# A change to a kernel

A Trainium2 kernel in Tile for eight cores. Each change is traced through the code before it is run; then its result is given, and at the end why.

## The inputs

From the reference program:

~~~python
kernel_name = 'mk_adaln_d1_jaxref_r4_076eb0'
~~~

The reference program's inputs, by name, type and shape, before any split over the cores:

~~~text
L0_attn_hidden_states: bfloat16 [2, 1024, 1024]
L0_attn_Wqkv: bfloat16 [3072, 1024]
L0_attn_q_ln_w: bfloat16 [1024]
L0_attn_q_ln_b: bfloat16 [1024]
L0_attn_k_ln_w: bfloat16 [1024]
L0_attn_k_ln_b: bfloat16 [1024]
L0_attn_Wout: bfloat16 [1024, 1024]
L0_ffn_Wg: bfloat16 [2752, 1024]
L0_ffn_Wu: bfloat16 [2752, 1024]
L0_ffn_Wd: bfloat16 [1024, 2752]
L0_ffn_ag: bfloat16 [2752]
L0_ffn_au: bfloat16 [2752]
L0_ffn_ad: bfloat16 [1024]
L0_c: bfloat16 [2, 1024]
L0_wmod: bfloat16 [1024, 6144]
~~~

## The kernel

This version passes the check below. Parts that the changes do not touch are left out, as marked.

~~~python
import numpy as np
import ml_dtypes
from concourse import mybir
import concourse.bass as bass
from concourse.libnrt import PhysicalAddress, logical_to_physical_core_id
from concourse.kernels.custom_comms.operand import DstId, remote_transfer
BF = mybir.dt.bfloat16
F32 = mybir.dt.float32
I32 = mybir.dt.int32
AF = mybir.ActivationFunctionType
ALU = mybir.AluOpType
AX = mybir.AxisListType
ET = mybir.EngineType
G8 = [list(range(8))]
NARM = 512
EPS = 1e-5
SCALE = 32 ** -0.5
MAX_NORM4 = 78.0 ** 2 * 32
def input_shard_spec():
    q4 = ("core_b", "hbm")
    return {
        "L0_attn_hidden_states": ("core_a", None, None),
# ... lines 23 to 25 left out
        "L0_attn_k_ln_b": (q4,),
        "L0_ffn_Wg": (q4, None),
        "L0_ffn_Wu": (q4, None),
        "L0_ffn_Wd": (None, q4),
        "L0_ffn_ag": (q4,),
        "L0_ffn_au": (q4,),
        "L0_wmod": (None, ("core_a", "core_b", "hbm")),
    }
def send(tc, cc, sem, writes, arrivals=None, acquire=()):
    for arm in tc.SwitchCoreId([ET.Pool], n=NARM):
        me = arm.logical % 8
        base = arm.logical - me
        tr = []
        for (r, mask, src, dst) in writes(me):
            pa = PhysicalAddress.from_phys(logical_to_physical_core_id(base + r, arm.node_id_4))
            tr.append(remote_transfer(dst_ids=[DstId(rid=pa.rid, pnc=pa.pnc)], dma_engine_mask=mask,
                                      remote_sem=sem.sem, src=src, dst=dst))
        if tr:
            cc.remote_dma_fused(tr)
        elif arrivals is None:
            cc.wait_entry_barrier(synchronizes=[])
        if arrivals is not None and arrivals(me):
            cc.wait_inc(sem, arrivals(me), acquire=list(acquire))
def alibi_tables():
    bf = ml_dtypes.bfloat16
    pos = np.arange(1024).reshape(8, 128)
    tab = np.zeros((4, 128, 8, 8, 5), dtype=bf)
    for r in range(4):
        for h in range(8):
            slope = 2.0 ** (-(r * 8 + h + 1) * 0.25)
            v = (np.float32(slope) * pos.astype(np.float32)).astype(np.float32)
            hi = v.astype(bf)
            mid = (v - hi.astype(np.float32)).astype(bf)
            lo = (v - hi.astype(np.float32) - mid.astype(np.float32)).astype(bf)
            for n, a in enumerate((hi, mid, lo, np.ones_like(hi), (-v).astype(bf))):
                tab[r, :, :, h, n] = a.T
    return tab.reshape(4, 128, 320)
def kernel(tc, ins, outs):
    nc = tc.nc
    x_d = ins["L0_attn_hidden_states"]
    wqkv_d = ins["L0_attn_Wqkv"]
    wout_d = ins["L0_attn_Wout"]
    wg_d, wu_d, wd_d = ins["L0_ffn_Wg"], ins["L0_ffn_Wu"], ins["L0_ffn_Wd"]
    bf = ml_dtypes.bfloat16
    ident_d = nc.inline_tensor(np.eye(128).astype(bf), name="ident_tab")
    ii = np.arange(128)
    cmask_d = nc.inline_tensor(np.where(ii[None, :] > ii[:, None], -1e30, 0.0).astype(bf), name="cmask_tab")
    alibi_d = nc.inline_tensor(alibi_tables(), name="alibi_tab")
    r4 = nc.sync.snap(nc.sync.partition_id() % 4)
    vb = nc.vector.snap(nc.vector.partition_id() // 4)
    with tc.tile_pool(name="sb", bufs=1) as sb, \
            tc.tile_pool(name="ps", bufs=1, space=bass.MemoryType.PSUM) as ps, \
            tc.tile_pool(name="dr", bufs=1, space=bass.MemoryType.DRAM) as dr:
        def tp_tile(shape, dt):
            return ps.tile(shape, dt, tag="tp", bufs=2, name="tp")
        def mm_tile():
            return ps.tile([128, 1024], F32, tag="mm", bufs=2, name="mm")
        def rsqrt(v, n, tag):
            y = sb.tile([128, n], F32, tag=tag + "y", name="nwy")
            t = sb.tile([128, n], F32, tag=tag + "t", name="nwt")
            nc.vector.tensor_scalar(v, v, EPS, None, ALU.add)
            nc.vector.tensor_scalar(t[:].bitcast(I32), v.bitcast(I32), 1, None, ALU.logical_shift_right)
            nc.vector.tensor_scalar(y[:].bitcast(I32), t[:].bitcast(I32), -1.0, float(0x5F3759DF), ALU.mult, ALU.add)
            nc.vector.tensor_scalar(v, v, -0.5, None, ALU.mult)
            for _ in range(2):
                nc.vector.tensor_tensor(t[:], y[:], y[:], ALU.mult)
                nc.vector.tensor_tensor(t[:], t[:], v, ALU.mult)
                nc.vector.scalar_tensor_tensor(y[:], t[:], 1.5, y[:], ALU.add, ALU.mult)
            return y
        V = sb.tile([128, 128], BF, name="V")
        nc.vector.memset(V[:], 0.0)
        nc.vector.memset(V[64:96, :], 1.0)
        ident = sb.tile([128, 128], BF, name="ident")
        cmask = sb.tile([128, 128], BF, name="cmask")
        identf = sb.tile([128, 128], F32, name="identf")
        alibi = sb.tile([128, 8, 8, 5], BF, name="alibi")
        cv = sb.tile([16, 128], BF, name="cv")
        nc.scalar.dma_start(out=cv[:], in_=ins["L0_c"].rearrange("b (k p) -> (b k) p", p=128))
        nc.scalar.dma_start(out=ident[:], in_=ident_d[:, :])
        wm = sb.tile([128, 8, 768], BF, tag="wm", name="wm")
        wm_v = ins["L0_wmod"].rearrange("(k p) n -> p k n", p=128)
        for k in range(0, 8, 2):
            nc.sync.dma_start(out=wm[:, k:k + 2, :], in_=wm_v[:, k:k + 2, :])
        x = sb.tile([128, 8, 1024], BF, tag="x", name="x")
        x_v = x_d[0].rearrange("(t p) d -> p t d", p=128)
        wq = sb.tile([128, 6, 1024], BF, tag="wq", name="wq")
        def load_x(t):
            nc.sync.dma_start(out=x[:, t:t + 2, :], in_=x_v[:, t:t + 2, :])
        nc.scalar.dma_start(out=x[:, 0:2, :], in_=x_v[:, 0:2, :])
        def load_wq(m):
            nc.sync.dma_start(out=wq[:, 2 * m:2 * m + 2, :],
                              in_=wqkv_d[bass.ds(r4 * 256 + m * 1024, 256), :].rearrange("(a p) d -> p a d", p=128))
        def hold(dst, src):
            nc.scalar.copy(dst, src)
        load_wq(0)
        qa = sb.tile([128, 8, 8, 64], BF, tag="qa", name="qa")
        ka = sb.tile([128, 8, 8, 64], BF, tag="ka", name="ka")
        va = sb.tile([128, 8, 8, 33], BF, tag="va", name="va")
        kz = [sb.tile([128, 2, 1024], BF, tag=f"kz{i}", name="kz") for i in range(2)]
        nc.gpsimd.memset(qa[:], 0.0)
        nc.gpsimd.memset(ka[:], 0.0)
        nc.gpsimd.memset(qa[:, :, :, 32:35], 1.0)
        nc.gpsimd.memset(va[:, :, :, 32:33], 1.0)
        for i in range(2):
            nc.gpsimd.memset(kz[i][64:128, 0, :], 0.0)
            nc.gpsimd.memset(kz[i][0:64, 1, :], 0.0)
        with tc.manual_schedule(engines={ET.SP}):
            tcv = tp_tile([128, 16], BF)
            nc.tensor.transpose(tcv[:], cv[:], ident[0:16, 0:16])
            cs = sb.tile([128, 16], BF, name="cs")
            nc.scalar.activation(cs[:], tcv[:], AF.Silu)
            cs_v = cs[:].rearrange("p (b k) -> p k b", b=2)
            mp = tp_tile([128, 12], F32)
            for k in range(8):
                for j in range(6):
                    nc.tensor.matmul(mp[:, 2 * j:2 * j + 2], wm[:, k, j * 128:(j + 1) * 128], cs_v[:, k, :],
                                     start=(k == 0 and j == 0), stop=(k == 7), skip_group_check=True)
            mods = sb.tile([128, 12], F32, name="mods")
            nc.scalar.copy(mods[:], mp[:])
            hold(wq[0:1, 2, 0:1], mods[0:1, 0:1])
            load_wq(1)
            for t in (2, 4, 6):
                load_x(t)
            nc.sync.dma_start(out=alibi[:].rearrange("p a b c -> p (a b c)"), in_=alibi_d[bass.ds(r4, 1), :, :].rearrange("r p f -> (r p) f"))
            nc.sync.dma_start(out=cmask[:], in_=cmask_d[:, :])
            nc.sync.dma_start(out=V[16:24, :], in_=ins["L0_ffn_ad"].rearrange("(k p) -> k p", p=128))
            for row, key in ((24, "L0_ffn_ag"), (29, "L0_ffn_au")):
                nc.sync.dma_start(out=V[row:row + 5, :], in_=ins[key][0:640].rearrange("(k p) -> k p", p=128))
            nc.sync.dma_start(out=V[34:35, 0:48], in_=ins["L0_ffn_au"][640:688].rearrange("(k p) -> k p", k=1))
            nc.sync.dma_start(out=V[34:35, 64:112], in_=ins["L0_ffn_ag"][640:688].rearrange("(k p) -> k p", k=1))
            for row, key in ((64, "L0_attn_q_ln_w"), (68, "L0_attn_k_ln_w"), (96, "L0_attn_q_ln_b"), (100, "L0_attn_k_ln_b")):
                nc.sync.dma_start(out=V[row:row + 4, :].rearrange("r (h d) -> r h d", h=2)[:, :, 0:32],
                                    in_=ins[key].rearrange("(r h d) -> r h d", h=2, d=32))
            modr = sb.tile([128, 8, 12], F32, name="modr")
            with tc.collective(replica_groups=G8, shared_outs=[modr[:]], sems=1) as cc:
                inc = cc.remote_dma_broadcast_einops(modr[:], mods[:], remote_sem=cc.sems[0], repeat="R p f -> S p R f")
                cc.wait_inc(cc.sems[0], inc, acquire=[modr[:]])
            xn = sb.tile([128, 8, 1024], BF, tag="xn", name="xn")
            wqT = sb.tile([128, 8, 768], BF, tag="wqT", name="wqT")
            hT = sb.tile([128, 8, 1024], BF, tag="big", name="hT")
            def ln1(t0, n):
                st = sb.tile([128, 4, 2, 6], F32, tag="st1", bufs=2, name="st1")
                mv = sb.tile([128, 4, 2], F32, tag="mv1", bufs=2, name="mv1")
                var = sb.tile([128, 4], F32, tag="var1", bufs=2, name="var1")
                for i in range(n):
                    for u in range(2):
                        nc.vector.bn_stats(st[:, i, u, :], x[:, t0 + i, u * 512:(u + 1) * 512])
                    nc.vector.bn_aggr(mv[:, i, :], st[:, i, :, :].rearrange("p a b -> p (a b)"))
                nc.vector.tensor_copy(var[:, 0:n], mv[:, 0:n, 1])
                rs = rsqrt(var[:, 0:n], n, f"ln1{t0}")
                for i in range(n):
                    nc.vector.tensor_scalar(xn[:, t0 + i, :], x[:, t0 + i, :], mv[:, i, 0:1], rs[:, i:i + 1], ALU.subtract, ALU.mult)
            last_hT = [None]
            last_st = [None]
            def make_hT(t0):
                for c in range(0, 8, 4):
                    th = tp_tile([128, 4, 2, 128], BF)
                    for i in range(4):
                        for t in range(2):
                            nc.tensor.transpose(th[:, i, t, :], xn[:, t0 + t, (c + i) * 128:(c + i + 1) * 128], ident[:])
                    for i in range(4):
                        src, dst = th[:, i].rearrange("p a b -> p (a b)"), hT[:, c + i, t0 * 128:(t0 + 2) * 128]
                        if t0 == 0 and i % 2:
                            last_hT[0] = nc.vector.tensor_scalar(dst, src, sc1[:, c + i:c + i + 1], mod[:, c + i:c + i + 1], ALU.mult, ALU.add)
                        else:
                            nc.scalar.activation(dst, src, AF.Identity, bias=mod[:, c + i:c + i + 1], scale=sc1[:, c + i:c + i + 1])
            qk = sb.tile([128, 8, 512], BF, tag="qk", name="qk")
            str_ = sb.tile([128, 2, 4, 16], F32, name="str_")
            stq = sb.tile([128, 8, 2, 2], F32, name="stq")
            def qk_mm(t):
                pq = mm_tile()
                for c in range(8):
                    nc.tensor.matmul(pq[:, 0:512], hT[:, c, t * 128:(t + 1) * 128], wqT[:, c, 0:512],
                                     start=(c == 0), stop=(c == 7))
                nc.scalar.copy(qk[:, t, :], pq[:, 0:512])
                nc.vector.tensor_scalar(qk[:, t, :], qk[:, t, :], 8.0, -8.0, ALU.min, ALU.max)
                bs = sb.tile([128, 2, 6], F32, tag="bsq", bufs=2, name="bsq")
                for a in range(2):
                    nc.vector.bn_stats(bs[:, a, :], qk[:, t, a * 256:(a + 1) * 256])
                    last_st[0] = nc.vector.bn_aggr(stq[:, t, a, :], bs[:, a, :])
            def exchange_stats(hf):
                with tc.collective(replica_groups=G8, shared_outs=[str_[:, hf]], sems=1, alternate_barrier_sems=True) as cc:
                    send(tc, cc, cc.sems[0], lambda me: [
                        (me // 4 * 4 + j, 0xF << (4 * j), stq[:, 4 * hf:4 * hf + 4].rearrange("p a b c -> p (a b c)"),
                         str_[:, hf, me % 4, :]) for j in range(4)])
                    cc.wait_inc(cc.sems[0], 16, acquire=[str_[:, hf]])
            def v_mm(t):
                pv = mm_tile()
                for c in range(8):
                    nc.tensor.matmul(pv[:, 0:256], hT[:, c, t * 128:(t + 1) * 128], wqT[:, c, 512:768],
                                     start=(c == 0), stop=(c == 7))
                nc.scalar.copy(va[:, t, :, 0:32], pv[:, 0:256].rearrange("p (h d) -> p h d", h=8))
                nc.vector.tensor_scalar(va[:, t, :, 0:32], va[:, t, :, 0:32], 8.0, -8.0, ALU.min, ALU.max)
            n2 = sb.tile([128, 2, 2], F32, name="n2")
            def qk_norm(hf):
                sv = str_[:, hf].rearrange("p r (a s) -> p r a s", s=2)
                mean = sb.tile([128, 8], F32, tag="mean", bufs=2, name="mean")
                ex2 = sb.tile([128, 4, 8], F32, tag="ex2", bufs=2, name="ex2")
                vv = sb.tile([128, 8], F32, tag="vv", bufs=2, name="vv")
                m2 = sb.tile([128, 8], F32, tag="m2", bufs=2, name="m2")
                nc.vector.tensor_tensor(ex2[:], sv[:, :, :, 0], sv[:, :, :, 0], ALU.mult)
                nc.vector.tensor_tensor(ex2[:], ex2[:], sv[:, :, :, 1], ALU.add)
                nc.vector.tensor_reduce(vv[:], ex2[:].rearrange("p r a -> p a r"), AX.X, ALU.add)
                nc.vector.tensor_reduce(mean[:], sv[:, :, :, 0].rearrange("p r a -> p a r"), AX.X, ALU.add)
                nc.vector.tensor_scalar(mean[:], mean[:], 0.25, None, ALU.mult)
                nc.vector.tensor_tensor(m2[:], mean[:], mean[:], ALU.mult)
                nc.vector.scalar_tensor_tensor(vv[:], vv[:], 0.25, m2[:], ALU.mult, ALU.subtract)
                nc.vector.tensor_scalar(vv[:], vv[:], 0.0, None, ALU.max)
                rq = rsqrt(vv[:], 8, f"lnqk{hf}")
                hm = sb.tile([128, 8], F32, tag="hm", bufs=2, name="hm")
                loc = stq[:, 4 * hf:4 * hf + 4].rearrange("p t a s -> p (t a) s")
                nc.vector.tensor_tensor(hm[:], loc[:, :, 0], mean[:], ALU.subtract)
                nc.vector.tensor_tensor(hm[:], hm[:], hm[:], ALU.mult)
                nc.vector.tensor_tensor(hm[:], hm[:], loc[:, :, 1], ALU.add)
                nc.vector.tensor_tensor(hm[:], hm[:], rq[:], ALU.mult)
                nc.vector.tensor_tensor(hm[:], hm[:], rq[:], ALU.mult)
                nc.vector.tensor_reduce(n2[:, hf, :], hm[:].rearrange("p (t a) -> p a t", a=2), AX.X, ALU.max)
                flag = score_flag() if hf else None
                nmr = sb.tile([128, 8], F32, tag="nmr", bufs=2, name="nmr")
                nc.vector.scalar_tensor_tensor(nmr[:], mean[:], -1.0, rq[:], ALU.mult, ALU.mult)
                for i in range(4):
                    t = 4 * hf + i
                    heads = lambda a: qk[:, t, a * 256:(a + 1) * 256].rearrange("p (h d) -> p h d", h=8)
                    nc.vector.tensor_scalar(qa[:, t, :, 0:32], heads(0), mean[:, 2 * i:2 * i + 1], rq[:, 2 * i:2 * i + 1],
                                            ALU.subtract, ALU.mult)
                    nc.scalar.activation(ka[:, t, :, 0:32], heads(1), AF.Identity, bias=nmr[:, 2 * i + 1:2 * i + 2],
                                         scale=rq[:, 2 * i + 1:2 * i + 2])
                return flag
            def score_flag():
                nm = sb.tile([128, 2], F32, name="nm")
                nc.vector.tensor_tensor(nm[:], n2[:, 0, :], n2[:, 1, :], ALU.max)
                nc.vector.tensor_tensor(nm[:], nm[:], coef[:, 0, :], ALU.mult)
                nb = sb.tile([128, 2], BF, name="nb")
                nc.vector.tensor_tensor(nb[:], nm[:], bterm[:], ALU.add)
                tf = tp_tile([1, 2, 128], BF)
                for a in range(2):
                    nc.tensor.transpose(tf[0:1, a, :], nb[:, a:a + 1], ident[:])
                fm = sb.tile([1, 2], F32, name="fm")
                nc.vector.tensor_reduce(fm[:], tf[0:1], AX.X, ALU.max)
                flag = sb.tile([1, 1], I32, name="flag")
                nc.vector.tensor_scalar(flag[:], fm[:, 0:1], fm[:, 1:2], MAX_NORM4, ALU.mult, ALU.is_gt)
                return flag
            def wq_tr(m):
                tq = tp_tile([128, 8, 128], BF)
                for c in range(8):
                    nc.tensor.transpose(tq[:, c, :], wq[:, m, c * 128:(c + 1) * 128], ident[:])
                nc.scalar.copy(wqT[:, :, m * 128:(m + 1) * 128], tq[:])
            wgT = sb.tile([128, 8, 688], BF, name="wgT")
            wuT = sb.tile([128, 8, 688], BF, name="wuT")
            nc.sync.dma_start_transpose(out=wqT[:, :, 512:768], in_=wqkv_d[bass.ds(r4 * 256 + 2048, 256), :])
            nc.sync.dma_start_transpose(out=wgT[:], in_=wg_d[:, :])
            nc.sync.dma_start_transpose(out=wuT[:], in_=wu_d[:, :])
            ln1(0, 2)
            wq_tr(0)
            wq_tr(1)
            mod = sb.tile([128, 48], F32, name="mod")
            nc.vector.tensor_copy(mod[:], modr[:].rearrange("p r (j b) -> p (r j) b", b=2)[:, :, bass.ds(vb, 1)].rearrange("p a b -> p (a b)"))
            sc1 = sb.tile([128, 16], F32, name="sc1")
            sc1_ins = nc.vector.tensor_scalar(sc1[:, 0:8], mod[:, 8:16], 1.0, None, ALU.add)
            nc.vector.tensor_scalar(sc1[:, 8:16], mod[:, 32:40], 1.0, None, ALU.add)
            make_hT(0)
            wq_tr(2)
            wq_tr(3)
            with tc.issue_after(sc1_ins.ins):
                ln1(2, 2)
            qk_mm(0)
            make_hT(2)
            with tc.issue_after(last_hT[0].ins):
                ln1(4, 2)
            qk_mm(1)
            make_hT(4)
            qk_mm(2)
            with tc.issue_after(last_hT[0].ins):
                ln1(6, 2)
            qk_mm(3)
            exchange_stats(0)
            make_hT(6)
            qk_mm(4)
            tv = tp_tile([128, 128], BF)
            nc.tensor.transpose(tv[:], V[:], ident[:])
            Vt = sb.tile([128, 128], F32, name="Vt")
            nc.vector.tensor_copy(Vt[:], tv[:])
            gab = sb.tile([128, 16], F32, name="gab")
            gtmp = sb.tile([128, 16], F32, name="gtmp")
            for o, c0 in ((0, 16), (8, 40)):
                sgn, m = gtmp[:, o:o + 8], mod[:, c0:c0 + 8]
                nc.vector.tensor_scalar(sgn, m, 0.0, 2.0, ALU.is_ge, ALU.mult)
                nc.vector.tensor_scalar(sgn, sgn, -1.0, None, ALU.add)
                nc.vector.scalar_tensor_tensor(gab[:, o:o + 8], m, -1.0, m, ALU.mult, ALU.max)
                nc.vector.scalar_tensor_tensor(gab[:, o:o + 8], gab[:, o:o + 8], 0.25, sgn, ALU.max, ALU.mult)
            nc.vector.tensor_tensor(gab[:, 8:16], gab[:, 8:16], Vt[:, 16:24], ALU.mult)
            lnq = sb.tile([128, 2, 2, 4], F32, name="lnq")
            for a in range(2):
                for w in range(2):
                    src = Vt[:, (64 if w == 0 else 96) + 4 * a:(64 if w == 0 else 96) + 4 * a + 4]
                    nc.vector.tensor_copy(lnq[:, a, w, :], src)
            for q0 in (0, 64):
                nc.vector.tensor_scalar(lnq[q0:q0 + 32, 0, :, :], lnq[q0:q0 + 32, 0, :, :], SCALE, None, ALU.mult)
            wb2 = sb.tile([128, 2, 2, 4], F32, name="wb2")
            for w, c0 in ((0, 64), (1, 96)):
                nc.vector.tensor_tensor(wb2[:, w, :, :].rearrange("p a b -> p (a b)"), Vt[:, c0:c0 + 8], Vt[:, c0:c0 + 8], ALU.mult)
            wbm = sb.tile([128, 4], BF, name="wbm")
# ... lines 328 to 330 left out
            wbt = sb.tile([4, 1], F32, name="wbt")
            nc.vector.tensor_reduce(wbt[:], tb[0:4, :], AX.X, ALU.max)
            wbd = sb.tile([4, 4], BF, name="wbd")
            nc.vector.tensor_scalar(wbd[:], ident[0:4, 0:4], wbt[:, 0:1], None, ALU.mult)
            ones4 = sb.tile([4, 128], BF, name="ones4")
            nc.vector.memset(ones4[:], 1.0)
            tb2 = tp_tile([128, 4], F32)
            nc.tensor.matmul(tb2[:], ones4[:], wbd[:], start=True, stop=True)
            coef = sb.tile([128, 2, 2], F32, name="coef")
            bterm = sb.tile([128, 2], F32, name="bterm")
            nc.vector.tensor_scalar(coef[:, 1, :], tb2[:, 2:4], 1e30, 1.0, ALU.mult, ALU.min)
            nc.vector.tensor_scalar(bterm[:], tb2[:, 2:4], 64.0 * 1.02, None, ALU.mult)
            nc.vector.tensor_scalar(coef[:, 0, :], tb2[:, 0:2], 256.0 * 1.02, None, ALU.mult)
            nc.vector.scalar_tensor_tensor(coef[:, 0, :], coef[:, 1, :], 1.0, coef[:, 0, :], ALU.add, ALU.mult)
            qk_mm(5)
            nc.gpsimd.tensor_copy(identf[:], ident[:])
            nc.gpsimd.tensor_copy(ka[:, :, :, 32:36], alibi[:, :, :, 0:4])
            nc.gpsimd.tensor_copy(qa[:, :, :, 35:36], alibi[:, :, :, 4:5])
            qk_mm(6)
            qk_norm(0)
            qk_mm(7)
            exchange_stats(1)
            flag = qk_norm(1)
            for t in range(8):
                v_mm(t)
            qTs = [sb.tile([128, 1024], BF, tag=f"qT{i}", name="qT") for i in range(2)]
            def head_transpose(a, p, act=False):
                src = (qa, ka)[a]
                tt = tp_tile([128, 8, 128], BF)
                for t in range(8):
                    nc.tensor.transpose(tt[:, t, :], src[:, t, 2 * p:2 * p + 2, :].rearrange("p h d -> p (h d)"), ident[:])
                tv_ = tt[:].rearrange("p a b -> p (a b)")
                if a == 0:
                    nc.vector.tensor_scalar(qTs[p % 2][:], tv_, lnq[:, a, 0, p:p + 1], lnq[:, a, 1, p:p + 1], ALU.mult, ALU.add)
                else:
                    for hh in range(2):
                        rw = slice(64 * hh, 64 * hh + 64)
                        if act and hh:
                            nc.scalar.activation(kz[0][rw, hh, :], tv_[rw], AF.Identity, bias=lnq[rw, a, 1, p:p + 1],
                                                 scale=lnq[rw, a, 0, p:p + 1])
                        else:
                            nc.vector.tensor_scalar(kz[p % 2][rw, hh, :], tv_[rw], lnq[rw, a, 0, p:p + 1], lnq[rw, a, 1, p:p + 1],
                                                    ALU.mult, ALU.add)
# ... lines 374 to 388 left out
            oR = sb.tile([128, 4, 2, 256], BF, name="oR")
            osb = sb.tile([128, 8, 256], BF, tag="osb", name="osb")
# ... lines 391 to 393 left out
            with tc.If(unsafe > 0, preferred_fallthrough_block=False):
# ... lines 395 to 399 left out
                head_transpose(0, 0)
            def s_mm(p, pt, hh, j, q0, c0, n):
                d0 = c0
                while n > 0:
                    w = min(n, 512 - c0 % 512)
                    nc.tensor.matmul(pt[:, c0:c0 + w], kz[p % 2][:, hh, j * 128:(j + 1) * 128], qTs[p % 2][:, q0:q0 + w],
                                     start=True, stop=True, skip_group_check=True)
                    c0, q0, n = c0 + w, q0 + w, n - w
                nc.tensor.matmul(pt[:, d0:d0 + 128], cmask[:], ident[:], start=False, stop=True, skip_group_check=True)
            def scores(u):
                p, parts = u
                pt = mm_tile()
                for (hh, j, c0, n) in parts:
                    s_mm(p, pt, hh, j, 128 * j, c0, n)
                pr = sb.tile([128, 1024], BF, tag="pr", bufs=4, name="pr")
                nc.scalar.activation(pr[:], pt[:], AF.Exp)
                return pr
            av = {}
            def apply_v(u, pr):
                p, parts = u
                for (hh, j, c0, n) in parts:
                    first = (p, hh) not in av
                    if first:
                        av[p, hh] = ps.tile([128, 8, 33], F32, tag="av", bufs=2, name="av")
                    for i in range(j, 8):
                        o = c0 + (i - j) * 128
                        nc.tensor.matmul(av[p, hh][:, i, :], pr[:, o:o + 128], va[:, j, 2 * p + hh, :],
                                         start=first, stop=True, skip_group_check=True)
                        first = False
            def normalize(p):
                for hh in range(2):
                    h = 2 * p + hh
                    rec = sb.tile([128, 8], F32, tag="rec", bufs=2, name="rec")
                    nc.vector.reciprocal(rec[:], av[p, hh][:, :, 32])
                    nc.vector.tensor_tensor(osb[:, :, h * 32:(h + 1) * 32], av[p, hh][:, :, 0:32],
                                            rec[:].unsqueeze(2).to_broadcast([128, 8, 32]), ALU.mult)
            def send_o(c):
                to = tp_tile([128, 8, 128], BF)
                for t in range(8):
                    nc.tensor.transpose(to[:, t, :], osb[:, t, c * 128:(c + 1) * 128], ident[:])
                oT = sb.tile([128, 1024], BF, tag="oT", bufs=2, name="oT")
                nc.vector.tensor_copy(oT[:], to[:].rearrange("p a b -> p (a b)"))
                with tc.collective(replica_groups=G8, shared_outs=[oR[:]], sems=1, alternate_barrier_sems=True) as cc:
                    send(tc, cc, cc.sems[0], lambda me: [
                        (me // 4 * 4 + j, 0xF << (4 * ((j - me) % 4)), oT[:, j * 256:(j + 1) * 256], oR[:, me % 4, c, :])
                        for j in range(4)])
                    cc.wait_inc(cc.sems[0], 16, acquire=[oR[:, :, c, :]])
            woT = sb.tile([128, 8, 1024], BF, tag="big", name="woT")
            nc.sync.dma_start_transpose(out=woT[:], in_=wout_d[:, :])
            wdT = sb.tile([128, 6, 1024], BF, tag="wqT", name="wdT")
            nc.sync.dma_start_transpose(out=wdT[:, 0:5, :], in_=wd_d[:, 0:640])
            wdr = sb.tile([128, 8, 48], BF, name="wdr")
            nc.sync.dma_start(out=wdr[:], in_=wd_d[:, 640:688].rearrange("(a p) i -> p a i", p=128))
            xo = sb.tile([128, 2, 1024], BF, name="xo")
            nc.sync.dma_start(out=xo[:], in_=x_d[0][bass.ds(r4 * 256, 256), :].rearrange("(t p) d -> p t d", p=128))
            wremT = sb.tile([128, 8, 112], BF, name="wremT")
            nc.gpsimd.memset(wremT[:], 0.0)
            nc.gpsimd.tensor_copy(wremT[:, :, 0:48], wuT[:, :, 640:688])
            nc.gpsimd.tensor_copy(wremT[:, :, 64:112], wgT[:, :, 640:688])
            def wd_rest():
                tw = tp_tile([128, 8, 128], BF)
                for a in range(8):
                    nc.tensor.transpose(tw[0:48, a, :], wdr[:, a, :], ident[:])
                nc.vector.tensor_copy(wdT[0:48, 5, :], tw[0:48].rearrange("p a b -> p (a b)"))
            def gate_rows():
                tg = tp_tile([16, 128], F32)
                nc.tensor.matmul(tg[:], gab[:], identf[:], start=True, stop=True)
                grow = sb.tile([16, 128], F32, name="grow")
                nc.vector.tensor_copy(grow[:], tg[:])
                gdram = dr.tile([16, 128], F32, name="gdram")
                nc.sync.dma_start(out=gdram[:], in_=grow[:])
                gB = sb.tile([128, 2048], F32, tag="wm", name="gB")
                nc.sync.dma_start(out=gB[:], in_=gdram[:].rearrange("a b -> (a b)").partition_broadcast(128))
                return gB
            fins = [sb.tile([128, 8, 1024], BF, tag=tg, name="fin") for tg in ("x", "xn")]
# ... lines 475 to 506 left out
        def bank(tag):
            return ps.tile([128, 512], F32, tag=tag, bufs=2, name="bank")
        with tc.manual_schedule(engines={ET.PE}):
# ... lines 510 to 512 left out
            def out_proj(t, n, c):
                for r in range(4):
                    nc.tensor.matmul(py[t][n], oR[:, r, c, t * 128:(t + 1) * 128], woT[:, 2 * r + c, n * 512:(n + 1) * 512],
                                     start=(c == 0 and r == 0), stop=(c == 1 and r == 3))
            def ln2(t):
                x1 = sb.tile([128, 1024], F32, tag=("va", "osb")[t], name="x1")
                st = sb.tile([128, 2, 6], F32, tag="st2", bufs=2, name="st2")
# ... lines 520 to 524 left out
                mv = sb.tile([128, 2], F32, tag="mv2", bufs=2, name="mv2")
                nc.vector.bn_aggr(mv[:], st[:].rearrange("p a b -> p (a b)"))
                rs = rsqrt(mv[:, 1:2], 1, f"ln2{t}")
                h2 = sb.tile([128, 1024], BF, tag="oT", bufs=2, name="h2")
                g = sb.tile([128, 4, 8, 128], BF, tag=("ka", "qk")[t], name="g")
# ... lines 530 to 544 left out
            def gather(g):
                with tc.collective(replica_groups=G8, shared_outs=[g[:, 1:4]], sems=1, alternate_barrier_sems=True) as cc:
                    send(tc, cc, cc.sems[0], lambda me: [
                        (me // 4 * 4 + (me % 4 + j) % 4, 0x1F << (5 * (j - 1)), g[:, 0].rearrange("p a b -> p (a b)"),
                         g[:, 4 - j].rearrange("p a b -> p (a b)")) for j in range(1, 4)])
                    cc.wait_inc(cc.sems[0], 15, acquire=[g[:, 1:4]])
            def wT(m, u, c):
                return (wgT, wuT)[u][:, c, m * 128:(m + 1) * 128] if m < 5 else wremT[:, c, :]
            def act(hid, m, cols, gate, up):
                k = cols.stop - cols.start
                sl = sb.tile([128, 512], BF, tag="sl", bufs=2, name="sl")
                if m < 5:
                    nc.scalar.activation(sl[:, 0:k], gate, AF.Silu, scale=Vt[:, 24 + m:25 + m])
                    nc.vector.scalar_tensor_tensor(hid[:, m, cols], up, Vt[:, 29 + m:30 + m], sl[:, 0:k], ALU.mult, ALU.mult)
                else:
                    nc.scalar.activation(sl[0:48, 0:k], gate, AF.Silu, scale=Vt[64:112, 34:35])
                    nc.vector.scalar_tensor_tensor(hid[0:48, m, cols], up, Vt[0:48, 34:35], sl[0:48, 0:k], ALU.mult, ALU.mult)
# ... lines 562 to 593 left out
            nbank = [0]
            def down(hid, s, n, last=True):
                po = bank(("tp", "av")[nbank[0] // 2 % 2])
                nbank[0] += 1
                for m in range(6):
                    w = 128 if m < 5 else 48
                    nc.tensor.matmul(po[:], hid[0:w, m, s * 128:(s + 1) * 128], wdT[0:w, m, n * 512:(n + 1) * 512],
                                     start=(m == 0), stop=(last and m == 5))
                return po
            pbrv = sb.tile([128, 6, 1024], BF, tag="wq", name="pbrv")
            def exchange(t, hid):
                pb = sb.tile([128, 3, 1024], BF, tag="pb", name="pb") if t else pbrv[:, 0:3, :]
                rv = sb.tile([128, 3, 1024], BF, tag="rv", name="rv") if t else pbrv[:, 3:6, :]
                with tc.collective(replica_groups=G8, shared_outs=[rv[:, 0:3, :]], sems=3, alternate_barrier_sems=True) as cc:
# ... lines 608 to 617 left out
                    for s in range(1, 4):
                        cc.wait_inc(cc.sems[s - 1], 16, acquire=[rv[:, 3 - s, :]])
                return rv
            out_v = outs[0].rearrange("b s d -> (b s) d").rearrange("(q t p) d -> t p q d", t=2, p=128)
# ... lines 622 to 645 left out
            hid0 = sb.tile([128, 6, 512], BF, tag="qa", name="hid")
# ... lines 647 to 652 left out
            acc = sb.tile([128, 1024], F32, tag="acc", name="acc")
            res0 = sb.tile([128, 1024], BF, tag="res", bufs=2, name="res")
# ... lines 655 to 658 left out
            def sum0(n):
                cs = slice(n * 512, (n + 1) * 512)
                nc.vector.tensor_tensor(acc[:, cs], acc[:, cs], rv[:, 0, cs], ALU.add)
                nc.vector.tensor_tensor(acc[:, cs], acc[:, cs], rv[:, 1, cs], ALU.add)
                nc.vector.tensor_tensor(acc[:, cs], acc[:, cs], rv[:, 2, cs], ALU.add)
                nc.vector.tensor_tensor(acc[:, cs], acc[:, cs], gB[:, 1024 + n * 512:1536 + n * 512], ALU.mult)
                nc.vector.tensor_tensor(res0[:, cs], acc[:, cs], x1a[:, cs], ALU.add)
            finish(0, [(res0, lambda: sum0(0)), (res0, lambda: sum0(1))])
            hid1 = sb.tile([128, 6, 512], BF, tag="hid", name="hid")
            gate_up(hid1, gb_, 0)
            rv1 = exchange(1, hid1)
            res1 = sb.tile([128, 1024], BF, tag="res", bufs=2, name="res")
            acc1 = sb.tile([128, 1024], F32, tag="acc", name="acc")
            pos = [down(hid1, 0, n, last=False) for n in range(2)]
            def sum1(n):
                cs = slice(n * 512, (n + 1) * 512)
                for s in range(3):
                    nc.tensor.matmul(pos[n][:], ident[:], rv1[:, s, cs], start=False, stop=(s == 2))
                nc.vector.tensor_tensor(acc1[:, cs], pos[n][:], gB[:, 1024 + n * 512:1536 + n * 512], ALU.mult)
                nc.vector.tensor_tensor(res1[:, cs], acc1[:, cs], x1b[:, cs], ALU.add)
            finish(1, [(res1, lambda: sum1(0)), (res1, lambda: sum1(1))])
~~~

## The check

Each version is built for the chip and then run in the instruction-level simulator with its race detector on. The run must end, and the outputs must be finite and agree with the reference within bounds. A version can fail by a data race, a semaphore race, a deadlock, NaN or inf, wrong values, a read of memory that it has not written, or a refusal by the build. The simulator fills memory that was never written with NaN and refuses most reads of bytes that still belong to an earlier tile. Tile gives a tile its slot at its first write; tiles of one tag take their slots in the order in which the code first writes them, while other ready work may be reordered; a deadlock over slots is found when the kernel is built.

## Change 1, to the kernel above

~~~diff
--- before.py
+++ after.py
@@ -29,7 +29,6 @@
         "L0_ffn_Wd": (None, q4),
         "L0_ffn_ag": (q4,),
         "L0_ffn_au": (q4,),
-        "L0_wmod": (None, ("core_a", "core_b", "hbm")),
     }
 def send(tc, cc, sem, writes, arrivals=None, acquire=()):
     for arm in tc.SwitchCoreId([ET.Pool], n=NARM):
@@ -71,7 +70,9 @@
     ii = np.arange(128)
     cmask_d = nc.inline_tensor(np.where(ii[None, :] > ii[:, None], -1e30, 0.0).astype(bf), name="cmask_tab")
     alibi_d = nc.inline_tensor(alibi_tables(), name="alibi_tab")
-    r4 = nc.sync.snap(nc.sync.partition_id() % 4)
+    pid = nc.sync.partition_id()
+    r4 = nc.sync.snap(pid % 4)
+    m256 = nc.sync.snap(pid * 256)
     vb = nc.vector.snap(nc.vector.partition_id() // 4)
     with tc.tile_pool(name="sb", bufs=1) as sb, \
             tc.tile_pool(name="ps", bufs=1, space=bass.MemoryType.PSUM) as ps, \
@@ -102,22 +103,19 @@
         cv = sb.tile([16, 128], BF, name="cv")
         nc.scalar.dma_start(out=cv[:], in_=ins["L0_c"].rearrange("b (k p) -> (b k) p", p=128))
         nc.scalar.dma_start(out=ident[:], in_=ident_d[:, :])
-        wm = sb.tile([128, 8, 768], BF, tag="wm", name="wm")
         wm_v = ins["L0_wmod"].rearrange("(k p) n -> p k n", p=128)
-        for k in range(0, 8, 2):
-            nc.sync.dma_start(out=wm[:, k:k + 2, :], in_=wm_v[:, k:k + 2, :])
+        wma = sb.tile([128, 8, 256], BF, name="wma")
+        nc.sync.dma_start(out=wma[:], in_=wm_v[:, :, bass.ds(m256, 256)])
         x = sb.tile([128, 8, 1024], BF, tag="x", name="x")
         x_v = x_d[0].rearrange("(t p) d -> p t d", p=128)
-        wq = sb.tile([128, 6, 1024], BF, tag="wq", name="wq")
+        wqr = sb.tile([128, 8, 768], BF, tag="wq", name="wqr")
         def load_x(t):
             nc.sync.dma_start(out=x[:, t:t + 2, :], in_=x_v[:, t:t + 2, :])
-        nc.scalar.dma_start(out=x[:, 0:2, :], in_=x_v[:, 0:2, :])
         def load_wq(m):
-            nc.sync.dma_start(out=wq[:, 2 * m:2 * m + 2, :],
-                              in_=wqkv_d[bass.ds(r4 * 256 + m * 1024, 256), :].rearrange("(a p) d -> p a d", p=128))
+            nc.sync.dma_start_transpose(out=wqr[:, :, m * 256:(m + 1) * 256], in_=wqkv_d[bass.ds(r4 * 256 + m * 1024, 256), :])
         def hold(dst, src):
             nc.scalar.copy(dst, src)
-        load_wq(0)
+        load_x(0)
         qa = sb.tile([128, 8, 8, 64], BF, tag="qa", name="qa")
         ka = sb.tile([128, 8, 8, 64], BF, tag="ka", name="ka")
         va = sb.tile([128, 8, 8, 33], BF, tag="va", name="va")
@@ -126,26 +124,41 @@
         nc.gpsimd.memset(ka[:], 0.0)
         nc.gpsimd.memset(qa[:, :, :, 32:35], 1.0)
         nc.gpsimd.memset(va[:, :, :, 32:33], 1.0)
+        A = sb.tile([128, 8, 128], BF, name="A")
+        R = sb.tile([128, 768], BF, name="R")
+        nc.vector.memset(R[:], 0.0)
+        nc.gpsimd.memset(A[:], 0.0)
         for i in range(2):
             nc.gpsimd.memset(kz[i][64:128, 0, :], 0.0)
             nc.gpsimd.memset(kz[i][0:64, 1, :], 0.0)
         with tc.manual_schedule(engines={ET.SP}):
+            load_wq(0)
+            load_wq(1)
             tcv = tp_tile([128, 16], BF)
             nc.tensor.transpose(tcv[:], cv[:], ident[0:16, 0:16])
             cs = sb.tile([128, 16], BF, name="cs")
             nc.scalar.activation(cs[:], tcv[:], AF.Silu)
             cs_v = cs[:].rearrange("p (b k) -> p k b", b=2)
-            mp = tp_tile([128, 12], F32)
-            for k in range(8):
-                for j in range(6):
-                    nc.tensor.matmul(mp[:, 2 * j:2 * j + 2], wm[:, k, j * 128:(j + 1) * 128], cs_v[:, k, :],
-                                     start=(k == 0 and j == 0), stop=(k == 7), skip_group_check=True)
             mods = sb.tile([128, 12], F32, name="mods")
-            nc.scalar.copy(mods[:], mp[:])
-            hold(wq[0:1, 2, 0:1], mods[0:1, 0:1])
-            load_wq(1)
-            for t in (2, 4, 6):
-                load_x(t)
+            def mod_mm(wm, b0, nb):
+                mp = tp_tile([128, 8], F32)
+                for k in range(8):
+                    for j in range(nb):
+                        nc.tensor.matmul(mp[:, 2 * j:2 * j + 2], wm[:, k, j * 128:(j + 1) * 128], cs_v[:, k, :],
+                                         start=(k == 0 and j == 0), stop=(k == 7), skip_group_check=True)
+                nc.scalar.copy(mods[:, 2 * b0:2 * (b0 + nb)], mp[:, 0:2 * nb])
+            mod = sb.tile([128, 48], F32, name="mod")
+            def mod_broadcast(b0, nb, m0):
+                modr = sb.tile([128, 8, 2 * nb], F32, name=f"modr{b0}")
+                with tc.collective(replica_groups=G8, shared_outs=[modr[:]], sems=1, alternate_barrier_sems=True) as cc:
+                    inc = cc.remote_dma_broadcast_einops(modr[:], mods[:, 2 * b0:2 * (b0 + nb)], remote_sem=cc.sems[0],
+                                                         repeat="R p f -> S p R f")
+                    cc.wait_inc(cc.sems[0], inc, acquire=[modr[:]])
+                nc.vector.tensor_copy(mod[:, m0:m0 + 8 * nb], modr[:].rearrange("p r (j b) -> p (r j) b", b=2)
+                                      [:, :, bass.ds(vb, 1)].rearrange("p a b -> p (a b)"))
+            mod_mm(wma, 0, 2)
+            hold(x[0:1, 2, 0:1], mods[0:1, 0:1])
+            load_x(2)
             nc.sync.dma_start(out=alibi[:].rearrange("p a b c -> p (a b c)"), in_=alibi_d[bass.ds(r4, 1), :, :].rearrange("r p f -> (r p) f"))
             nc.sync.dma_start(out=cmask[:], in_=cmask_d[:, :])
             nc.sync.dma_start(out=V[16:24, :], in_=ins["L0_ffn_ad"].rearrange("(k p) -> k p", p=128))
@@ -156,48 +169,61 @@
             for row, key in ((64, "L0_attn_q_ln_w"), (68, "L0_attn_k_ln_w"), (96, "L0_attn_q_ln_b"), (100, "L0_attn_k_ln_b")):
                 nc.sync.dma_start(out=V[row:row + 4, :].rearrange("r (h d) -> r h d", h=2)[:, :, 0:32],
                                     in_=ins[key].rearrange("(r h d) -> r h d", h=2, d=32))
-            modr = sb.tile([128, 8, 12], F32, name="modr")
-            with tc.collective(replica_groups=G8, shared_outs=[modr[:]], sems=1) as cc:
-                inc = cc.remote_dma_broadcast_einops(modr[:], mods[:], remote_sem=cc.sems[0], repeat="R p f -> S p R f")
-                cc.wait_inc(cc.sems[0], inc, acquire=[modr[:]])
-            xn = sb.tile([128, 8, 1024], BF, tag="xn", name="xn")
+            mod_broadcast(0, 2, 0)
             wqT = sb.tile([128, 8, 768], BF, tag="wqT", name="wqT")
-            hT = sb.tile([128, 8, 1024], BF, tag="big", name="hT")
+            xT = sb.tile([128, 8, 1024], BF, tag="big", name="xT")
+            rs1 = sb.tile([128, 8], F32, name="rs1")
             def ln1(t0, n):
                 st = sb.tile([128, 4, 2, 6], F32, tag="st1", bufs=2, name="st1")
                 mv = sb.tile([128, 4, 2], F32, tag="mv1", bufs=2, name="mv1")
                 var = sb.tile([128, 4], F32, tag="var1", bufs=2, name="var1")
+                aug = sb.tile([128, 4, 4], BF, tag="aug", bufs=2, name="aug")
                 for i in range(n):
                     for u in range(2):
                         nc.vector.bn_stats(st[:, i, u, :], x[:, t0 + i, u * 512:(u + 1) * 512])
                     nc.vector.bn_aggr(mv[:, i, :], st[:, i, :, :].rearrange("p a b -> p (a b)"))
                 nc.vector.tensor_copy(var[:, 0:n], mv[:, 0:n, 1])
-                rs = rsqrt(var[:, 0:n], n, f"ln1{t0}")
+                nc.vector.tensor_copy(aug[:, 0:n, 0:3], mv[:, 0:n, 0].unsqueeze(2).to_broadcast([128, n, 3]))
+                nc.vector.tensor_tensor(aug[:, 0:n, 1], mv[:, 0:n, 0], aug[:, 0:n, 0], ALU.subtract)
+                y = rsqrt(var[:, 0:n], n, f"ln1{t0}")
+                nc.vector.scalar_tensor_tensor(aug[:, 0:n, 3], var[:, 0:n], 2.0, y[:], ALU.mult, ALU.mult)
+                nc.vector.tensor_copy(rs1[:, t0:t0 + n], y[:])
+                ta = tp_tile([4, 4, 128], BF)
                 for i in range(n):
-                    nc.vector.tensor_scalar(xn[:, t0 + i, :], x[:, t0 + i, :], mv[:, i, 0:1], rs[:, i:i + 1], ALU.subtract, ALU.mult)
+                    nc.tensor.transpose(ta[:, i, :], aug[:, i, :], ident[:])
+                nc.vector.tensor_copy(A[0:4, t0:t0 + n, :], ta[:, 0:n, :])
             last_hT = [None]
             last_st = [None]
-            def make_hT(t0):
+            def make_xT(t0):
                 for c in range(0, 8, 4):
                     th = tp_tile([128, 4, 2, 128], BF)
                     for i in range(4):
                         for t in range(2):
-                            nc.tensor.transpose(th[:, i, t, :], xn[:, t0 + t, (c + i) * 128:(c + i + 1) * 128], ident[:])
-                    for i in range(4):
-                        src, dst = th[:, i].rearrange("p a b -> p (a b)"), hT[:, c + i, t0 * 128:(t0 + 2) * 128]
-                        if t0 == 0 and i % 2:
-                            last_hT[0] = nc.vector.tensor_scalar(dst, src, sc1[:, c + i:c + i + 1], mod[:, c + i:c + i + 1], ALU.mult, ALU.add)
-                        else:
-                            nc.scalar.activation(dst, src, AF.Identity, bias=mod[:, c + i:c + i + 1], scale=sc1[:, c + i:c + i + 1])
+                            nc.tensor.transpose(th[:, i, t, :], x[:, t0 + t, (c + i) * 128:(c + i + 1) * 128], ident[:])
+                    nc.scalar.copy(xT[:, c:c + 4, t0 * 128:(t0 + 2) * 128], th[:].rearrange("p i t q -> p i (t q)"))
+            def aug_rows(c0, n):
+                pu = mm_tile()
+                for c in range(8):
+                    nc.tensor.matmul(pu[0:4, 0:n], ub[:, c, :], wqr[:, c, c0:c0 + n], start=(c == 0), stop=(c == 7))
+                rb = sb.tile([4, 512], BF, name="rb")
+                nc.vector.tensor_copy(rb[:, 0:n], pu[0:4, 0:n])
+                nc.vector.scalar_tensor_tensor(R[0:4, c0:c0 + n], rb[:, 0:n], e2[:, 0:1], pu[0:4, 0:n], ALU.mult, ALU.subtract)
+            def scale_w(c0, n):
+                for c in range(8):
+                    if c % 2:
+                        nc.scalar.activation(wqT[:, c, c0:c0 + n], wqr[:, c, c0:c0 + n], AF.Identity, scale=sc1[:, c:c + 1])
+                    else:
+                        nc.vector.tensor_scalar(wqT[:, c, c0:c0 + n], wqr[:, c, c0:c0 + n], sc1[:, c:c + 1], None, ALU.mult)
             qk = sb.tile([128, 8, 512], BF, tag="qk", name="qk")
             str_ = sb.tile([128, 2, 4, 16], F32, name="str_")
             stq = sb.tile([128, 8, 2, 2], F32, name="stq")
             def qk_mm(t):
                 pq = mm_tile()
                 for c in range(8):
-                    nc.tensor.matmul(pq[:, 0:512], hT[:, c, t * 128:(t + 1) * 128], wqT[:, c, 0:512],
-                                     start=(c == 0), stop=(c == 7))
-                nc.scalar.copy(qk[:, t, :], pq[:, 0:512])
+                    nc.tensor.matmul(pq[:, 0:512], xT[:, c, t * 128:(t + 1) * 128], wqT[:, c, 0:512],
+                                     start=(c == 0), stop=False)
+                nc.tensor.matmul(pq[:, 0:512], A[:, t, :], R[:, 0:512], start=False, stop=True)
+                nc.scalar.activation(qk[:, t, :], pq[:, 0:512], AF.Copy, scale=rs1[:, t:t + 1])
                 nc.vector.tensor_scalar(qk[:, t, :], qk[:, t, :], 8.0, -8.0, ALU.min, ALU.max)
                 bs = sb.tile([128, 2, 6], F32, tag="bsq", bufs=2, name="bsq")
                 for a in range(2):
@@ -212,9 +238,11 @@
             def v_mm(t):
                 pv = mm_tile()
                 for c in range(8):
-                    nc.tensor.matmul(pv[:, 0:256], hT[:, c, t * 128:(t + 1) * 128], wqT[:, c, 512:768],
-                                     start=(c == 0), stop=(c == 7))
-                nc.scalar.copy(va[:, t, :, 0:32], pv[:, 0:256].rearrange("p (h d) -> p h d", h=8))
+                    nc.tensor.matmul(pv[:, 0:256], xT[:, c, t * 128:(t + 1) * 128], wqT[:, c, 512:768],
+                                     start=(c == 0), stop=False)
+                nc.tensor.matmul(pv[:, 0:256], A[:, t, :], R[:, 512:768], start=False, stop=True)
+                nc.scalar.activation(va[:, t, :, 0:32], pv[:, 0:256].rearrange("p (h d) -> p h d", h=8), AF.Copy,
+                                     scale=rs1[:, t:t + 1])
                 nc.vector.tensor_scalar(va[:, t, :, 0:32], va[:, t, :, 0:32], 8.0, -8.0, ALU.min, ALU.max)
             n2 = sb.tile([128, 2, 2], F32, name="n2")
             def qk_norm(hf):
@@ -265,55 +293,41 @@
                 flag = sb.tile([1, 1], I32, name="flag")
                 nc.vector.tensor_scalar(flag[:], fm[:, 0:1], fm[:, 1:2], MAX_NORM4, ALU.mult, ALU.is_gt)
                 return flag
-            def wq_tr(m):
-                tq = tp_tile([128, 8, 128], BF)
-                for c in range(8):
-                    nc.tensor.transpose(tq[:, c, :], wq[:, m, c * 128:(c + 1) * 128], ident[:])
-                nc.scalar.copy(wqT[:, :, m * 128:(m + 1) * 128], tq[:])
-            wgT = sb.tile([128, 8, 688], BF, name="wgT")
-            wuT = sb.tile([128, 8, 688], BF, name="wuT")
-            nc.sync.dma_start_transpose(out=wqT[:, :, 512:768], in_=wqkv_d[bass.ds(r4 * 256 + 2048, 256), :])
-            nc.sync.dma_start_transpose(out=wgT[:], in_=wg_d[:, :])
-            nc.sync.dma_start_transpose(out=wuT[:], in_=wu_d[:, :])
+            e2 = sb.tile([4, 1], F32, name="e2")
+            nc.vector.tensor_copy(e2[:], ident[0:4, 2:3])
             ln1(0, 2)
-            wq_tr(0)
-            wq_tr(1)
-            mod = sb.tile([128, 48], F32, name="mod")
-            nc.vector.tensor_copy(mod[:], modr[:].rearrange("p r (j b) -> p (r j) b", b=2)[:, :, bass.ds(vb, 1)].rearrange("p a b -> p (a b)"))
+            make_xT(0)
             sc1 = sb.tile([128, 16], F32, name="sc1")
+            ub = sb.tile([128, 8, 4], BF, name="ub")
             sc1_ins = nc.vector.tensor_scalar(sc1[:, 0:8], mod[:, 8:16], 1.0, None, ALU.add)
-            nc.vector.tensor_scalar(sc1[:, 8:16], mod[:, 32:40], 1.0, None, ALU.add)
-            make_hT(0)
-            wq_tr(2)
-            wq_tr(3)
-            with tc.issue_after(sc1_ins.ins):
-                ln1(2, 2)
+            nc.vector.tensor_copy(ub[:, :, 0:3], sc1[:, 0:8].unsqueeze(2).to_broadcast([128, 8, 3]))
+            nc.vector.tensor_copy(ub[:, :, 3], mod[:, 0:8])
+            for t0 in (2, 4, 6):
+                nc.sync.dma_start_transpose(out=xT[:, :, t0 * 128:(t0 + 2) * 128], in_=x_d[0][t0 * 128:(t0 + 2) * 128, :])
+            for t0 in (4, 6):
+                hold(x[0:1, t0, 0:1], sc1[0:1, 0:1])
+                load_x(t0)
+            load_wq(2)
+            wmb = sb.tile([128, 8, 512], BF, tag="wm", name="wmb")
+            nc.sync.dma_start(out=wmb[:], in_=wm_v[:, :, bass.ds(m256 * 2 + 2048, 512)])
+            scale_w(0, 512)
+            aug_rows(0, 512)
             qk_mm(0)
-            make_hT(2)
-            with tc.issue_after(last_hT[0].ins):
-                ln1(4, 2)
+            ln1(2, 2)
             qk_mm(1)
-            make_hT(4)
             qk_mm(2)
-            with tc.issue_after(last_hT[0].ins):
-                ln1(6, 2)
+            ln1(4, 2)
             qk_mm(3)
             exchange_stats(0)
-            make_hT(6)
             qk_mm(4)
+            ln1(6, 2)
+            mod_mm(wmb, 2, 4)
+            qk_mm(5)
+            mod_broadcast(2, 4, 16)
             tv = tp_tile([128, 128], BF)
             nc.tensor.transpose(tv[:], V[:], ident[:])
             Vt = sb.tile([128, 128], F32, name="Vt")
             nc.vector.tensor_copy(Vt[:], tv[:])
-            gab = sb.tile([128, 16], F32, name="gab")
-            gtmp = sb.tile([128, 16], F32, name="gtmp")
-            for o, c0 in ((0, 16), (8, 40)):
-                sgn, m = gtmp[:, o:o + 8], mod[:, c0:c0 + 8]
-                nc.vector.tensor_scalar(sgn, m, 0.0, 2.0, ALU.is_ge, ALU.mult)
-                nc.vector.tensor_scalar(sgn, sgn, -1.0, None, ALU.add)
-                nc.vector.scalar_tensor_tensor(gab[:, o:o + 8], m, -1.0, m, ALU.mult, ALU.max)
-                nc.vector.scalar_tensor_tensor(gab[:, o:o + 8], gab[:, o:o + 8], 0.25, sgn, ALU.max, ALU.mult)
-            nc.vector.tensor_tensor(gab[:, 8:16], gab[:, 8:16], Vt[:, 16:24], ALU.mult)
             lnq = sb.tile([128, 2, 2, 4], F32, name="lnq")
             for a in range(2):
                 for w in range(2):
@@ -342,10 +356,11 @@
             nc.vector.tensor_scalar(bterm[:], tb2[:, 2:4], 64.0 * 1.02, None, ALU.mult)
             nc.vector.tensor_scalar(coef[:, 0, :], tb2[:, 0:2], 256.0 * 1.02, None, ALU.mult)
             nc.vector.scalar_tensor_tensor(coef[:, 0, :], coef[:, 1, :], 1.0, coef[:, 0, :], ALU.add, ALU.mult)
-            qk_mm(5)
             nc.gpsimd.tensor_copy(identf[:], ident[:])
             nc.gpsimd.tensor_copy(ka[:, :, :, 32:36], alibi[:, :, :, 0:4])
             nc.gpsimd.tensor_copy(qa[:, :, :, 35:36], alibi[:, :, :, 4:5])
+            scale_w(512, 256)
+            aug_rows(512, 256)
             qk_mm(6)
             qk_norm(0)
             qk_mm(7)
@@ -353,6 +368,19 @@
             flag = qk_norm(1)
             for t in range(8):
                 v_mm(t)
+            wgT = sb.tile([128, 8, 688], BF, name="wgT")
+            wuT = sb.tile([128, 8, 688], BF, name="wuT")
+            gab = sb.tile([128, 16], F32, name="gab")
+            gtmp = sb.tile([128, 16], F32, name="gtmp")
+            def gates():
+                nc.vector.tensor_scalar(sc1[:, 8:16], mod[:, 32:40], 1.0, None, ALU.add)
+                for o, c0 in ((0, 16), (8, 40)):
+                    sgn, m = gtmp[:, o:o + 8], mod[:, c0:c0 + 8]
+                    nc.vector.tensor_scalar(sgn, m, 0.0, 2.0, ALU.is_ge, ALU.mult)
+                    nc.vector.tensor_scalar(sgn, sgn, -1.0, None, ALU.add)
+                    nc.vector.scalar_tensor_tensor(gab[:, o:o + 8], m, -1.0, m, ALU.mult, ALU.max)
+                    nc.vector.scalar_tensor_tensor(gab[:, o:o + 8], gab[:, o:o + 8], 0.25, sgn, ALU.max, ALU.mult)
+                nc.vector.tensor_tensor(gab[:, 8:16], gab[:, 8:16], Vt[:, 16:24], ALU.mult)
             qTs = [sb.tile([128, 1024], BF, tag=f"qT{i}", name="qT") for i in range(2)]
             def head_transpose(a, p, act=False):
                 src = (qa, ka)[a]
@@ -444,6 +472,8 @@
                         (me // 4 * 4 + j, 0xF << (4 * ((j - me) % 4)), oT[:, j * 256:(j + 1) * 256], oR[:, me % 4, c, :])
                         for j in range(4)])
                     cc.wait_inc(cc.sems[0], 16, acquire=[oR[:, :, c, :]])
+            nc.sync.dma_start_transpose(out=wgT[:], in_=wg_d[:, :])
+            nc.sync.dma_start_transpose(out=wuT[:], in_=wu_d[:, :])
             woT = sb.tile([128, 8, 1024], BF, tag="big", name="woT")
             nc.sync.dma_start_transpose(out=woT[:], in_=wout_d[:, :])
             wdT = sb.tile([128, 6, 1024], BF, tag="wqT", name="wdT")
@@ -462,6 +492,7 @@
                     nc.tensor.transpose(tw[0:48, a, :], wdr[:, a, :], ident[:])
                 nc.vector.tensor_copy(wdT[0:48, 5, :], tw[0:48].rearrange("p a b -> p (a b)"))
             def gate_rows():
+                gates()
                 tg = tp_tile([16, 128], F32)
                 nc.tensor.matmul(tg[:], gab[:], identf[:], start=True, stop=True)
                 grow = sb.tile([16, 128], F32, name="grow")
~~~

### Trace

1. The diff, in order.
 - The `L0_wmod` entry leaves the shard spec, and `pid`, `r4` and `m256` are made on SP.
 - `wm` (tag "wm") becomes `wma` [128,8,256]. `wq` becomes `wqr` [128,8,768] on the same tag, filled by transposing DMA.
 - `A` and `R` are new and zeroed. `mod_mm` and `mod_broadcast` run twice, giving two `modr` tiles.
 - `ln1` gains `aug`, `rs1` and `ta` (tag "tp"). `xn` is dropped, and `hT` becomes `xT` on "big".
 - `aug_rows` (`rb`, "mm") and `scale_w` are new. `qk_mm` and `v_mm` add one matmul and scale the copy.
 - `e2`, `ub` and `wmb` (tag "wm") are new. `gab` moves into `gates()`, called by `gate_rows`, and the `wgT`/`wuT` loads move later.

2. Do the modulation columns line up? The first part takes columns 256·pid to 256·pid+255, so core 0 has 0–255 and core 7 has 1792–2047. That is 16 blocks of 128, landing in `mod[:, 0:16]` as (r j) with j=2. The second starts at `m256 * 2 + 2048`: core 0 at 2048, core 3 at 3584, core 7 at 5632 up to 6143. These are 32 blocks for `mod[:, 16:48]`. `mods[:, 0:4]` and `mods[:, 4:12]` are disjoint. All 48 columns are covered, provided the unsharded input is whole; the spec lines left out do not contradict that.

3. Is the folded layer norm the same algebra? `rsqrt` leaves `v` = -0.5(var+eps), so `aug[...,3]` = 2·v·y = -std. Columns 0, 1 and 2 hold bf(mean), mean-bf(mean) and bf(mean). `ub` holds three copies of 1+scale, then the shift. `e2` is `ident[0:4, 2:3]` = [0,0,1,0], so rows 0, 1 and 3 of `R` are -pu and row 2 is rb-pu. The sum is -mean·pu + std·(shift·W). Scaling by `rs1` gives the normalised product plus shift·W. Rows 4–127 of `A` and `R` are zero by memset. The values agree.

4. Are bytes written before they are read? `wqr` columns 0:512 come from `load_wq(0)` and `load_wq(1)`, and 512:768 from `load_wq(2)` before `scale_w(512, 256)`. `xT` columns 0:256 come from `make_xT(0)`; 256:1024 come from three transposes of `x_d`. `x[:, 4:8]` is loaded before `ln1(4, 2)` and `ln1(6, 2)`. `aug[:, 0:2, :]` has all four columns written before the transposes i=0,1, and only `ta[:, 0:n]` is copied. `sc1[:, 8:16]` is now written in `gates()`; its reader is left out and is not guessed at. No printed read lacks a writer.

5. Are the new operands legal? `ta` is a bf16 transpose of [128,4] into [4,128], K=128. `pu[0:4, 0:512]` is one 2 KiB bank. The `scalar_tensor_tensor` in `aug_rows` has `rb` and `e2` in SBUF and only `pu` in PSUM, within the one-PSUM-tensor rule that the Trainium skill gives for VectorE on the PSUM page. Both new matmuls close groups with `start=False, stop=True`. `AF.Copy` with a [128,1] scale is a new form; the skill describes scale as an immediate or a per-partition pointer, though it says Copy gets special operand handling. A small doubt stays.

6. Waits and order. The removed `hold(wq...)` guarded `load_wq(1)` only for pacing. On SP the new order is wma, x0, two transposes, x2, small loads, x transposes, held x4 and x6, wq2, wmb. The holds at x4 and x6 wait on `sc1`, which waits on the first broadcast, whose `mods` need only `wma`, `cv` and `ident`, all issued earlier. No cycle appears. Transposes against remote sends are ordered by Tile. `gB` reuses "wm" after `wmb`, whose last reader `mod_mm(wmb, 2, 4)` is earlier in code.

7. Does SBUF still hold it? Removing `xn` frees nothing, since `fins` keeps tag "xn" at 16384 bytes. "wm" drops from 12288 to 8192 (`gB` is 2048·4), but `wma` adds 4096. The `modr` pair is 128+256, equal to the old 384. Net growth is A 2048 + R 1536 + rb 1024 + rs1 32 + aug 64 + e2 32 + ub 64 = 4800 bytes. The total must be formed.

8. Bytes per partition, new version, small tiles rounded to 32.
 - V, ident, cmask, identf, alibi, cv: 2176. wma 4096, wm 8192: 14464.
 - x 16384, wq 12288: 43136. qa and ka 16384, va 4224, kz 8192: 71936.
 - A, R: 75520. cs, mods, mod, modr: 672, giving 76192.
 - wqT 12288, big 16384: 104864. rs1 32, and st1, mv1, var1, aug 576: 105472. Newton tags 512: 105984. rb 1024, e2, ub, sc1 160: 107168.
 - qk 8192, str_ and stq 640, bsq 128: 116128. n2 and the qk_norm tiles 608, flag tiles 128: 116864. Vt 512, and lnq to bterm 544: 117920.
 - wgT and wuT 22016, gab and gtmp 128: 140064. qT 4096, oR 4096, osb 4096: 152352. pr 8192, rec 64, oT 4096: 164704.
 - wdr 768, xo 4096, wremT 1792, grow 512: 171872. xn 16384: 188256. st2 and mv2 192, sl 2048: 190496.
 - pb and rv 12288, hid 6144, acc 4096, res 4096: 217120.

9. The SBUF page of the Trainium skill leaves about 208 KiB on trn2 after the 16 KiB descriptor scratch, which is 212992 bytes. The old sum is 217120-4800 = 212320, which fits with 672 to spare, in keeping with a passing kernel. The new sum exceeds the limit by 4128. Can a line win that back? Each tag keeps `bufs` slots of its largest tile, and no tag disappears from the printed code: "xn", "wm", "wq" and "big" all keep later users. Unseen lines can only add tiles. The one way out is a scratch smaller than 16 KiB, which the printed lines do not show.

10. Weighing. The arithmetic, slot reuse, column ranges and ordering close. The byte total does not: the build is forecast to stop for lack of SBUF space, before any simulation. A lesser risk, also at the build, is the Copy activation with a pointer scale. If the true limit lies more than 4 KiB higher, the version would likely pass.

Verdict before the run: the build refuses it (chance of passing: 35 in 100).

### Result

The version was refused by the build.

~~~text
ValueError: Not enough space for pool "sb" with 212.03125 kb per partition, max_allocated=0 in MemoryType.SB. There was 207.8740234375 kb per partition left
Pool allocated at kernel.py:91
~~~

## Trying a fix

Steps 7 to 9 found this. The 212.03125 kb is step 8's 217120 bytes; the 207.8740234375 kb left is 212863, so 4257 must go. `wma` on "xn" gives 4096, and its slot otherwise waits idle for `fins`; `R` on "hid" gives 1536, before `hid1`.

~~~diff
--- before.py
+++ after.py
@@ -105,5 +105,5 @@
         nc.scalar.dma_start(out=ident[:], in_=ident_d[:, :])
         wm_v = ins["L0_wmod"].rearrange("(k p) n -> p k n", p=128)
-        wma = sb.tile([128, 8, 256], BF, name="wma")
+        wma = sb.tile([128, 8, 256], BF, tag="xn", name="wma")
         nc.sync.dma_start(out=wma[:], in_=wm_v[:, :, bass.ds(m256, 256)])
         x = sb.tile([128, 8, 1024], BF, tag="x", name="x")
@@ -126,5 +126,5 @@
         nc.gpsimd.memset(va[:, :, :, 32:33], 1.0)
         A = sb.tile([128, 8, 128], BF, name="A")
-        R = sb.tile([128, 768], BF, name="R")
+        R = sb.tile([128, 768], BF, tag="hid", name="R")
         nc.vector.memset(R[:], 0.0)
         nc.gpsimd.memset(A[:], 0.0)
~~~

The pool falls to 211488 bytes, 1375 under the room. `wma` is last read by `mod_mm(wma, 0, 2)` and `R` by the last `v_mm`, both before the later tiles of their tags are first written, so no slot cycle is expected. Left-out users of the tags would likely come later too. What the space fault may have hidden weighs more: the `AF.Copy` with a pointer scale, the order of SP transposes beside the broadcasts, and values never yet simulated. Chance of passing: 73 in 100.

The patched version passed the check.

The run confirms that the build now finds room and that slots, races and values hold in the simulator; it was not run on a chip. The patch cures the fault for the check: 5632 bytes are really freed, and all of change 1 stays. It gives up only separate slots, so the tile of `fins` on tag "xn" must follow the last read of `wma`, and `hid1` that of `R`. Neither hunk was run alone.

## Why change 1 failed

The deciding rule is how the pool is sized, and its sum equals the figure that the build printed: every tag holds its `bufs` slots (one in this pool unless the `tile()` call says more) of the largest tile it ever carries, whatever the lifetimes, and all tags are added. Before the change the total was 212320 bytes, 543 under the room of 212863 that the refusal printed, taken to be the same for both versions. That small margin alone protected these lines; the 4800 bytes of new tiles overran it.

On a chip. The build refuses this version, so no program exists and nothing reaches a chip.

The trace in hindsight. The forecast was right, and steps 7 to 9 decided it. The sum of step 8 agrees with the build to the byte, so the lines left out added no tag to the total.

Step 9 is false on the limit: "which is 212992 bytes" should be 212863. Hence "The new sum exceeds the limit by 4128" should be 4257, and "fits with 672 to spare" should be 543. The skill page's 208 KiB is approximate. Step 9's "no tag disappears from the printed code" passes over `modr`, whose 384 bytes step 7 had already set against its two successors.

The refusal settles step 9's doubt about a smaller scratch. The activation form doubted in step 5 is not touched by the repair, and the patched version passed with it. The gap of step 4 about `sc1[:, 8:16]` likewise stayed and passed.

By the sum, both edits are needed: `wma` alone would leave 213024 bytes, still 161 over (not run).

To carry over. When a change near the SBUF limit adds tiles, add, for every tag, its `bufs` times its largest tile in bytes, remembering that a tile dropped from a tag with another user at least as large frees nothing; a tile needed only early and alone on a one-slot tag can take another one-slot tag whose tiles are all first written after its last read, which frees the smaller of the two slots.
